# A change to a kernel

A Trainium2 kernel in raw Bass. Each change is traced through the code before it is run; then its result is given, and at the end why.

## The inputs

The reference program's inputs, by name, type and shape:

~~~text
x: float32 [8, 56, 256]
ctx_2048: float32 [8, 1500, 256]
mask_BxS2_bk0: bool [8, 1500]
L0_ffn_router_w: float32 [8, 256]
L0_ffn_down_w: float32 [8, 16, 256]
L0_ffn_up_w: float32 [8, 256, 16]
L1_ffn_router_w: float32 [16, 256]
L1_ffn_w_gate: float32 [16, 256, 176]
L1_ffn_w_up: float32 [16, 256, 176]
L1_ffn_w_down: float32 [16, 176, 256]
L1_ffn_sh_gate: float32 [256, 704]
L1_ffn_sh_up: float32 [256, 704]
L1_ffn_sh_down: float32 [704, 256]
L1_ffn_sh_gate_w: float32 [256, 1]
L2_xattn_Wq: float32 [256, 256]
L2_xattn_bq: float32 [256]
L2_xattn_Wkv: float32 [256, 512]
L2_xattn_bkv: float32 [512]
L2_xattn_Wp: float32 [256, 256]
L2_xattn_bp: float32 [256]
L2_ffn_router_w: float32 [8, 256]
L2_ffn_w1: float32 [8, 256, 64]
L2_ffn_w2: float32 [8, 64, 256]
L2_ffn_w3: float32 [8, 256, 64]
L3_xattn_wq: float32 [256, 2048]
L3_xattn_wk: float32 [256, 512]
L3_xattn_wv: float32 [256, 512]
L3_xattn_wo: float32 [2048, 256]
L3_xattn_wk_ctx: float32 [256, 512]
L3_xattn_wv_ctx: float32 [256, 512]
L3_xattn_q_norm_w: float32 [128]
L3_xattn_k_norm_w: float32 [128]
L3_ffn_gate_w: float32 [256, 16]
L3_ffn_w1: float32 [16, 256, 128]
L3_ffn_w2: float32 [16, 128, 256]
L3_ffn_w3: float32 [16, 256, 128]
L3_ffn_ws1: float32 [256, 256]
L3_ffn_ws2: float32 [256, 256]
L3_ffn_ws3: float32 [256, 256]
~~~

## The kernel

This version passes the check below. Parts that the changes do not touch are left out, as marked.

~~~python
from contextlib import ExitStack
import numpy as np
import concourse.bass as bass
from concourse import mybir
F32 = mybir.dt.float32
F32R = mybir.dt.float32r
BF16 = mybir.dt.bfloat16
FP16 = mybir.dt.float16
U8 = mybir.dt.uint8
U16 = mybir.dt.uint16
ALU = mybir.AluOpType
ACT = mybir.ActivationFunctionType
AX = mybir.AxisListType
B, S, D = 8, 56, 256
M = 1500
KC = D // 128
SLOT = 64
NT = B * SLOT // 128
TOK = NT * 128
CH = 125
NCH = M // CH
NB = 3
# ... lines 23 to 26 left out
class Signal:
    def __init__(self, sem):
        self.sem, self.base = sem, 0
    def at(self, n):
        return self.base + n
    def close(self, n):
        self.base += n
class Chain:
    def __init__(self, sem):
        self.sem, self.n = sem, 0
    def link(self, eng, ins):
        self.n = self.n + 1
        ins.then_inc(self.sem, 1)
        eng.wait_ge(self.sem, self.n)
class Core:
    pass
def signal(core, name):
    if name not in core.signals:
        core.signals[name] = Signal(core.ctx.enter_context(core.nc.semaphore(name)))
    return core.signals[name]
def open_core(nc, ctx, dram):
    core = Core()
    core.nc, core.ctx, core.dram, core.signals = nc, ctx, dram, {}
    def sb(name, shape, dt):
        return ctx.enter_context(nc.sbuf_tensor(name, shape, dt))
    core.x = sb("x_tok", [128, NT, D], F32)
    core.hn = sb("h_tok", [128, NT, D], F32)
    core.hT = sb("h_dim", [128, KC, TOK], F32)
    core.ident = sb("ident", [128, 128], F32)
    core.ident_b = sb("ident_b", [128, 128], BF16)
    core.halfneg = sb("halfneg", [128, 32], F32)
    core.pick = sb("pick", [128, 2], F32)
    core.dve = Chain(ctx.enter_context(nc.semaphore("dve_step")))
# ... lines 60 to 66 stand in the diff
            sp.dma_start(core.cT[:, k, b * M:(b + 1) * M],
                         core.dram["ctxT"][k * 128:(k + 1) * 128, b * M:(b + 1) * M]).then_inc(core.cT_loaded[t], 16)
def stage_start(core):
    nc, dram = core.nc, core.dram
    loaded = signal(core, "loaded")
    zeroed = signal(core, "zeroed")
    with nc.Block() as block:
        @block.sync
        def _(sp):
            sp.wait_ge(zeroed.sem, zeroed.at(1))
            for b in range(B):
                p = SLOT * (b % 2)
                sp.dma_start(core.x[p:p + S, b // 2, :], dram["x"][b]).then_inc(loaded.sem, 16)
            sp.dma_start(core.ident[:, :], dram["ident"]).then_inc(loaded.sem, 16)
            sp.dma_start(core.pick[:, :], dram["pick"]).then_inc(loaded.sem, 16)
            load_context(core, sp, 0)
            sp.wait_ge(loaded.sem, loaded.at(16 * (B + 2)))
        @block.vector
        def _(dve):
            dve.memset(core.x[:, :, :], 0.0).then_inc(zeroed.sem, 1)
            dve.memset(core.halfneg[:, :], -0.5).then_inc(zeroed.sem, 1)
            dve.wait_ge(loaded.sem, loaded.at(16 * (B + 2)))
# ... lines 89 to 95 stand in the diff
    with ExitStack() as st:
        stats = st.enter_context(nc.sbuf_tensor(f"ln_stats{normed.base}", [128, NT, 6], F32))
        mv = st.enter_context(nc.sbuf_tensor(f"ln_mv{normed.base}", [128, NT, 2], F32))
        ve = st.enter_context(nc.sbuf_tensor(f"ln_ve{normed.base}", [128, NT], F32))
# ... lines 100 to 109 stand in the diff
                last = dve.bn_stats(stats[:, t, :], core.x[:, t, :])
            core.dve.link(dve, last)
            for t in range(NT):
                last = dve.bn_aggr(mv[:, t, :], stats[:, t, :])
            core.dve.link(dve, last)
            dve.tensor_scalar(ve[:, :], mv[:, :, 1], EPS, None, ALU.add).then_inc(var_ready.sem, 1)
            dve.wait_ge(rstd_ready.sem, rstd_ready.at(1))
            for t in range(NT):
                dve.tensor_scalar(core.hn[:, t, :], core.x[:, t, :], mv[:, t, 0:1], rstd[:, t:t + 1],
                                  ALU.subtract, ALU.mult).then_inc(normed.sem, 1)
            dve.wait_ge(turned.sem, turned.at(1))
            dve.tensor_copy(core.hT[:, 0, :], ps[:, 0, :]).then_inc(hT_ready.sem, 1)
        @block.gpsimd
        def _(pool):
            pool.wait_ge(var_ready.sem, var_ready.at(1))
            pool.tensor_tensor(rstd[:, :], ve[:, :], core.halfneg[:, 0:NT], ALU.pow).then_inc(rstd_ready.sem, 1)
        @block.tensor
        def _(pe):
            for k in range(KC):
                for t in range(NT):
                    pe.wait_ge(normed.sem, normed.at(t + 1))
                    last = pe.transpose(ps[:, k, t * 128:(t + 1) * 128], core.hn[:, t, k * 128:(k + 1) * 128],
                                        core.ident[:, :])
                last.then_inc(turned.sem, 1)
        @block.scalar
        def _(act):
            act.wait_ge(turned.sem, turned.at(2))
            act.activation(core.hT[:, 1, :], ps[:, 1, :], ACT.Copy).then_inc(hT_ready.sem, 1)
    var_ready.close(1); rstd_ready.close(1); normed.close(NT); turned.close(KC); hT_ready.close(2)
def stage_memory_attention(core, first):
    nc, dram = core.nc, core.dram
    tag = "m0" if first else "m1"
    sig = {n: signal(core, n) for n in (
        "ctx_loaded", "ctxT_loaded", "mask_loaded", "mask_ready", "ma_scored", "ma_max", "ma_exp",
        "ma_turned", "ma_probs_dve", "ma_probs_act", "ma_read", "ma_added")}
    with ExitStack() as st:
# ... lines 146 to 160 left out
        block = st.enter_context(nc.Block())
        scale = float(D) ** -0.5
        W = M // NB
        @block.sync
# ... lines 165 to 170 stand in the diff
                src = dram["ctx"][b].rearrange("(n p c) d -> p n (c d)", n=NB, p=CH)
                dst = cN[:, b % 4, :, :].rearrange("p (n c) d -> p n (c d)", n=NB)
                for p in (slice(0, LONG), slice(LONG, CH)):
                    sp.dma_start(dst[p], src[p]).then_inc(core.cN_loaded[b % 4].sem, 16)
                if first and b in (1, 3):
                    load_context(core, sp, 2 + b // 2)
# ... lines 177 to 202 left out
        def _(act):
            for t in range(NT):
                act.wait_ge(sig["ma_max"].sem, sig["ma_max"].at(t + 1))
                if t >= 2:
                    act.wait_ge(sig["ma_turned"].sem, sig["ma_turned"].at(NB * (t - 1)))
                act.activation(probs[:, t % 2, :].rearrange("q (n c p) -> q n c p", n=NB, p=CH),
                               ps[:, t % 2, :, 0:W].rearrange("q n (p c) -> q n c p", p=CH),
                               ACT.Exp, bias=nmax[:, t:t + 1], scale=scale,
                               accum_out=zsum[:, t:t + 1]).then_inc(sig["ma_exp"].sem, 1)
                act.wait_ge(sig["ma_turned"].sem, sig["ma_turned"].at(NB * t + 2))
                if t >= 1:
                    act.wait_ge(sig["ma_read"].sem, sig["ma_read"].at(t))
                act.activation(probsT[:, 4:8, :], ps[0:CH, t % 2, 1, :].rearrange("p (c q) -> p c q", q=128),
                               ACT.Copy).then_inc(sig["ma_probs_act"].sem, 1)
# ... lines 217 to 283 left out
def stage_experts(core, tag, experts, top, chunks, gated, weighing, low=False, shared=None):
    nc, dram = core.nc, core.dram
    E = experts
    ER = E + (shared == "sigmoid")
    G = E + (shared is not None)
# ... lines 289 to 292 left out
    sig = {n: signal(core, n) for n in names}
    wsig = [signal(core, f"ex_weights_loaded{j}") for j in range(RING)]
    with ExitStack() as st:
        def sb(name, shape, dt):
            return st.enter_context(nc.sbuf_tensor(tag + name, shape, dt))
# ... lines 298 to 310 left out
        parts = sb("parts", [128, NT, 3, G], BF16)
# ... lines 312 to 318 left out
        if not low:
            hTp = sb("hTp", [128, 2, KC, TOK], F32R)
            wp = sb("wp", [128, 2, 2, HID], F32R)
        if low:
            hTb = sb("hTb", [128, KC, TOK], BF16)
            wb = sb("wb", [128, 2, 2 * KC * 128 + D], BF16)
# ... lines 325 to 332 stand in the diff
        @block.sync
        def _(sp):
            sp.dma_start(rw[:, :, :], dram[tag + "router"]).then_inc(sig["ex_router_loaded"].sem, 16)
            sp.dma_start(tri[:, :, :], dram[f"tri{E}"]).then_inc(sig["ex_router_loaded"].sem, 16)
            for c in range(chunks):
                if c >= RING:
                    sp.wait_ge(sig["ex_down"].sem, sig["ex_down"].at(c - RING + 1))
                load = wsig[c % RING]
                sp.dma_start(w[:, c % RING, :], dram[tag + "w"][c]).then_inc(load.sem, 16)
                sp.dma_start(rep[:, c % RING, :].bitcast(U16), dram[tag + "rep"][:, c * 128:(c + 1) * 128]).then_inc(load.sem, 16)
        def loaded(eng, c):
            eng.wait_ge(wsig[c % RING].sem, wsig[c % RING].at(32 * (c // RING + 1)))
        @block.vector
        def _(dve):
            link = lambda ins: core.dve.link(dve, ins)
            if low:
                dve.tensor_copy(hTb[:, :, :], core.hT[:, :, :]).then_inc(sig["ex_consts"].sem, 1)
# ... lines 350 to 355 left out
            dve.memset(a[:, :, :], 0.0).then_inc(sig["ex_consts"].sem, 1)
# ... lines 357 to 359 left out
                   .then_inc(sig["ex_consts"].sem, 1)
# ... lines 361 to 398 left out
            dve.tensor_copy(rest[:, :, :], gates[:, :, :]).then_inc(sig["ex_parts"].sem, 1)
            dve.wait_ge(sig["ex_gatesT"].sem, sig["ex_gatesT"].at(1))
            dve.tensor_copy(gT[:, :], gps).then_inc(sig["ex_gates"].sem, 1)
            for c in range(chunks):
# ... lines 403 to 413 left out
                src = hid if gated else sg
# ... lines 415 to 421 left out
        def _(act):
# ... lines 423 to 433 left out
            if shared == "sigmoid":
                act.activation(es1[:, :, :], sh[:, :, E:ER], ACT.Exp).then_inc(sig["ex_exp"].sem, 1)
            for c in range(chunks):
# ... lines 437 to 439 left out
                act.activation(sg[:, c % 2, :], psw[:, c % 2, 0, 0:B * S], ACT.Silu).then_inc(sig["ex_silu"].sem, 1)
                w_hi(c + 2)
        @block.tensor
        def _(pe):
            pe.wait_ge(sig["ex_router_loaded"].sem, sig["ex_router_loaded"].at(32))
            for t in range(NT):
                for k in range(KC):
# ... lines 447 to 462 stand in the diff
                    pe.wait_ge(sig["ex_cast"].sem, sig["ex_cast"].at(c + 1))
                else:
                    pe.wait_ge(sig["ex_lo"].sem, sig["ex_lo"].at(c + 1))
                for n in range(2 if gated else 1):
                    passes = [(k, x, y) for k in range(KC) for x, y in (PASSES[:1] if low else PASSES)]
                    for k, x, y in passes:
                        at = (n * KC + k) * 128
# ... lines 470 to 477 stand in the diff
                for t in range(NT):
# ... lines 479 to 488 stand in the diff
                 ("ex_gates", 1), ("ex_consts", 2), ("ex_hi", chunks * (not low)), ("ex_lo", chunks * (not low)),
                 ("ex_h_hi", 1 - low), ("ex_cast", chunks * low), ("ex_hidden", chunks),
                 ("ex_silu", chunks), ("ex_used", 1), ("ex_act", chunks), ("ex_down", chunks),
                 ("ex_router_loaded", 32)):
        sig[n].close(k)
# ... lines 494 to 498 left out
    e, _, i, s = EXPERTS[tag]
# ... lines 500 to 504 left out
TQ = B * S
# ... lines 506 to 517 left out
SLOTS = (0, 1, 2)
# ... lines 519 to 523 left out
def stage_keys(core):
    nc, dram = core.nc, core.dram
# ... lines 526 to 528 left out
    sig = {n: signal(core, n) for n in names}
# ... lines 530 to 532 left out
    with ExitStack() as st:
        sb = lambda n, s, d: st.enter_context(nc.sbuf_tensor("kv_" + n, s, d))
# ... lines 535 to 551 left out
        pt = st.enter_context(nc.psum_tensor("kv_pt", [128, 2, KC, 512], F32))
        queries = Queries(core, st)
        block = st.enter_context(nc.Block())
# ... lines 555 to 608 left out
            dve.wait_ge(sig["lin_w"].sem, sig["lin_w"].at(32))
# ... lines 610 to 644 left out
        def _(pool):
            def context_lo(q):
                if q < NG:
                    pool.wait_ge(sig["kv_c_hi"].sem, sig["kv_c_hi"].at(q + 1))
                    pool.tensor_tensor(cp[:, q % 2, 1, :, :], core.cT[:, :, q * QC * CH:(q + 1) * QC * CH],
                                       cp[:, q % 2, 0, :, :].bitcast(F32), ALU.subtract).then_inc(sig["kv_c_lo"].sem, 1)
            context_lo(0)
            context_lo(1)
            for q in range(NG):
                context_lo(q + 2)
                pool.wait_ge(sig["kv_scaled"].sem, sig["kv_scaled"].at(q + 1))
                if q >= 2:
                    pool.wait_ge(sig["kv_quantised"].sem, sig["kv_quantised"].at(q - 1))
                scale = spread(rs[:, q % 2, :].rearrange("p (c n) -> p c n", c=QC), 3, HD2)
                pool.tensor_tensor(k16[:, q % 2, :].rearrange("p (c n d) -> p c n d", c=QC, d=HD2),
                                   kv[:, q % 2, :, 0:D].rearrange("p c (n d) -> p c n d", d=HD2), scale, ALU.mult)\
                    .then_inc(sig["kv_rounded"].sem, 1)
# ... lines 662 to 666 left out
                        act.wait_ge(sig["made"].sem, sig["made"].at(QC * (q - 1)))
# ... lines 668 to 673 left out
                act.wait_ge(sig["made"].sem, sig["made"].at(n + 1))
# ... lines 675 to 694 left out
            pe.wait_ge(sig["lin_w"].sem, sig["lin_w"].at(32))
# ... lines 696 to 707 left out
                      .then_inc(sig["made"].sem, 1)
# ... lines 709 to 738 left out
    link = lambda ins: core.dve.link(eng, ins)
# ... lines 740 to 752 left out
    at = SLOT * (h % 2)
# ... lines 754 to 758 left out
class Queries:
    def __init__(self, core, st):
        self.core = core
        nc = core.nc
        names = ("q_w", "q_bias", "q_made", "q_ready", "q_turned", "q_copied", "q_stored")
        self.sig = {n: signal(core, n) for n in names}
        sb = lambda n, s, d: st.enter_context(nc.sbuf_tensor("q_" + n, s, d))
# ... lines 766 to 777 left out
        core, sig = self.core, self.sig
# ... lines 779 to 781 left out
        core, sig = self.core, self.sig
# ... lines 783 to 789 left out
        core, sig = self.core, self.sig
# ... lines 791 to 793 left out
    def made(self, pe):
        core, sig = self.core, self.sig
# ... lines 796 to 803 left out
        core, sig, q = self.core, self.sig, self.q
        link = lambda ins: core.dve.link(dve, ins)
# ... lines 806 to 816 left out
        core, sig = self.core, self.sig
# ... lines 818 to 824 left out
        sig = self.sig
# ... lines 826 to 830 left out
    def close(self):
        for n, k in (("q_w", 32), ("q_bias", 1), ("q_made", 1), ("q_ready", 1), ("q_turned", 1),
                     ("q_copied", 1), ("q_stored", 32)):
            self.sig[n].close(k)
# ... lines 835 to 845 left out
def stage_quantised_attention(core):
    nc, dram = core.nc, core.dram
    names = ("qa_scored", "qa_maxed", "qa_final", "qa_scored2", "qa_exped", "qa_rounded", "qa_pv", "qa_evac",
             "qa_const", "qa_minus", "qa_vmax", "qa_vscale", "qa_vready", "qa_svrow", "qa_wp")
    sem = {n: core.ctx.enter_context(nc.semaphore(n)) for n in names}
    aux, vload, stored, gathered = ([core.ctx.enter_context(nc.semaphore(f"qa_{n}{j}")) for j in range(2)]
                                    for n in ("aux", "vload", "stored", "gathered"))
    VC = NC2 // VPART
# ... lines 854 to 859 left out
    with ExitStack() as st:
        sb = lambda n, s, d: st.enter_context(nc.sbuf_tensor("qa_" + n, s, d))
# ... lines 862 to 875 left out
        pa = st.enter_context(nc.psum_tensor("qa_pa", [128, 3, 512], F32))
        pb = st.enter_context(nc.psum_tensor("qa_pb", [128, 4, 512], F32))
        pv = st.enter_context(nc.psum_tensor("qa_pv", [128, 512], F32))
        block = st.enter_context(nc.Block())
        def wait(eng, name, value):
            if value > 0:
                eng.wait_ge(sem[name], value)
# ... lines 883 to 968 left out
        def _(pool):
# ... lines 970 to 972 left out
            def values(pair, part):
# ... lines 974 to 978 left out
                src = vst[0:CH, j, at:at + VC, :].rearrange("p c (e d) -> p c e d", d=HD2)
# ... lines 980 to 1081 left out
        def _(dve):
# ... lines 1083 to 1100 left out
            for n, (kind, h, t, col) in enumerate(units):
# ... lines 1102 to 1109 left out
                else:
                    src = pa[0:1, SLOTS[n % 3], 0:TQ]
# ... lines 1112 to 1149 left out
def stage_project(core):
    nc = core.nc
    made, added = signal(core, "made"), signal(core, "pj_added")
    with ExitStack() as st:
        ps = st.enter_context(nc.psum_tensor("pj_ps", [128, NT, 512], F32))
        block = st.enter_context(nc.Block())
        @block.tensor
        def _(pe):
            for t in range(NT):
                for k in range(KC):
                    pe.matmul(ps[:, t, 0:D], core.oT[:, k, t * 128:(t + 1) * 128], core.wp[:, k, :], start=(k == 0),
                              stop=False)
                pe.matmul(ps[:, t, 0:D], core.ones_p[:, :], core.bp_3[:, :], start=False, stop=True).then_inc(made.sem, 1)
        @block.vector
        def _(dve):
            for t in range(NT):
                dve.wait_ge(made.sem, made.at(t + 1))
                dve.tensor_tensor(core.x[:, t, :], ps[:, t, 0:D], core.x[:, t, :], ALU.add).then_inc(added.sem, 1)
    made.close(NT); added.close(NT)
HG, KG, HDG = 16, 4, 128
HALF = HDG // 2
QW, KW = HG * HDG, KG * HDG
PAIR = 2 * S
CB = NCH // 4
NB = 3
BANK = NCH * CH // NB
UNITS = HG // 2
RMS_EPS = 1e-6
def stage_grouped_inputs(core):
    nc, dram = core.nc, core.dram
    names = ("lin_w", "ahead", "gi_tables", "made", "copied", "gi_v_made", "squared", "var_ready", "rstd_ready", "normed",
             "gi_rotated", "turned", "gi_out", "gi_v_out", "stored_once")
    sig = {n: signal(core, n) for n in names}
    HA = HG + KG
    with ExitStack() as st:
        sb = lambda n, s, d: st.enter_context(nc.sbuf_tensor("gi_" + n, s, d))
# ... lines 1186 to 1190 left out
        raw = sb("raw", [128, 2, HA, HDG], F32)
        var = sb("var", [128, HA], F32)
        rstd = sb("rstd", [128, HA], F32)
        n_ = sb("n", [128, HA, 2, HALF], F32)
# ... lines 1195 to 1200 stand in the diff
        block = st.enter_context(nc.Block())
        kinds = ((0, 0, HG), (1, HG, HA))
        @block.sync
# ... lines 1204 to 1209 stand in the diff
                    sp.dma_start(dram["v_self"][2 * t + j], v[SLOT * j:SLOT * j + S, t, :])\
                      .then_inc(sig["stored_once"].sem, 16)
            sp.wait_ge(sig["stored_once"].sem, sig["stored_once"].at(16 * 2 * NT))
# ... lines 1213 to 1226 left out
                last.then_inc(sig["made"].sem, 1)
# ... lines 1228 to 1236 left out
                pe.wait_ge(sig["gi_rotated"].sem, sig["gi_rotated"].at(t + 1))
# ... lines 1238 to 1240 left out
                        pe.wait_ge(sig["gi_out"].sem, sig["gi_out"].at(n - 1))
# ... lines 1242 to 1247 left out
        def _(act):
            def square(t):
                act.wait_ge(sig["made"].sem, sig["made"].at(t + 1))
                if t >= 2:
                    act.wait_ge(sig["normed"].sem, sig["normed"].at(t - 1))
                act.activation(raw[:, t % 2, :, :], ps[:, :, :], ACT.Copy).then_inc(sig["copied"].sem, 1)
                if t >= 1:
                    act.wait_ge(sig["var_ready"].sem, sig["var_ready"].at(t))
                act.wait_ge(sig["copied"].sem, sig["copied"].at(t + 1))
# ... lines 1257 to 1262 stand in the diff
                    square(t + 1)
                for c in range(HA // 4):
                    n = t * (HA // 4) + c
                    act.wait_ge(sig["turned"].sem, sig["turned"].at(n + 1))
                    for j in range(2):
                        src = pt[:, n % 2, :].rearrange("p (h b s) -> p b h s", h=4, b=2)[:, j, :, 0:S]
                        dst = core.qT[:, 2 * t + j, 4 * c:4 * c + 4, :] if c < HG // 4 else core.kT[:, 2 * t + j, :, :]
                        ins = act.activation(dst, src, ACT.Copy)
                    ins.then_inc(sig["gi_out"].sem, 1)
        @block.gpsimd
        def _(pool):
            for t in range(NT):
                pool.wait_ge(sig["var_ready"].sem, sig["var_ready"].at(t + 1))
                pool.tensor_tensor(rstd[:, :], var[:, :], core.halfneg[:, 0:HA], ALU.pow)\
                    .then_inc(sig["rstd_ready"].sem, 1)
        @block.vector
        def _(dve):
            link = lambda ins: core.dve.link(dve, ins)
            dve.wait_ge(sig["lin_w"].sem, sig["lin_w"].at(32))
            for i in range(2):
                for f in range(2):
                    for a in range(2):
                        ins = dve.tensor_tensor(by[:, i, f, a, :], norm_w[:, i, a * HALF:(a + 1) * HALF],
# ... lines 1286 to 1299 stand in the diff
                    for a in range(2):
                        ins = dve.tensor_tensor(r[:, lo:hi, a, :], n_[:, lo:hi, a, :],
                                                spread(by[:, i, 0, a, :], 1, hi - lo), ALU.mult)
                        ins = dve.tensor_tensor(tmp[:, lo:hi, a, :], n_[:, lo:hi, 1 - a, :],
                                                spread(by[:, i, 1, 1 - a, :], 1, hi - lo), ALU.mult)
                link(ins)
# ... lines 1306 to 1311 stand in the diff
                 ("gi_out", steps), ("gi_v_out", NT), ("stored_once", 16 * 2 * NT)):
# ... lines 1313 to 1331 stand in the diff
        V = sb("V", [CH, NCH + 1, KW], F32)
        ss = sb("ss", [CH, 2, KG], F32)
        rstd = sb("rstd", [CH, 2, KG], F32)
        kn = sb("kn", [CH, 3, KG, HDG + 1], F32)
# ... lines 1336 to 1352 left out
        block = st.enter_context(nc.Block())
# ... lines 1354 to 1356 left out
        def wait(eng, name, value):
            if not (isinstance(value, int) and value <= 0):
                eng.wait_ge(sem[name], value)
# ... lines 1360 to 1371 left out
            return core.qT[:, bass.ds(b, 1), :, :].rearrange("p o h s -> p (o h) s")
        def own_in(b):
# ... lines 1374 to 1385 stand in the diff
                                 src[bass.ds(b, 1), :, :, n * CB * CH:(n + 1) * CB * CH].rearrange("o p k m -> (o p) k m"))\
                      .then_inc(sem[f"ga_ct{n % 2}"], 16)
                wait(sp, "ga_pv", KG * b)
                sp.dma_start(V[0:S, NCH, :], dram["v_self"][bass.ds(b, 1)].rearrange("o s n -> (o s) n"))\
                  .then_inc(sem["ga_vself"], 16)
            run(sp, body)
        @block.gpsimd
        def _(pool):
            def k_lo(b, c):
                wait(pool, "ga_k_hi", NCH * b + c + 1)
                pool.tensor_tensor(keys_at(1, c), kf[:, c % 2, :, :], keys_at(0, c), ALU.subtract)\
                    .then_inc(sem["ga_k_lo"], 1)
            def body(b, last_batch):
                for c in range(NCH):
                    wait(pool, "ga_summed", NCH * b + c + 1)
                    pool.tensor_tensor(rstd[:, c % 2, :], ss[:, c % 2, :], core.halfneg[0:CH, 0:KG], ALU.pow)\
                        .then_inc(sem["ga_rstd"], 1)
                    if c >= 2:
                        k_lo(b, c - 2)
                k_lo(b, NCH - 2)
                k_lo(b, NCH - 1)
# ... lines 1407 to 1414 stand in the diff
                if i == 1:
                    if c < 2:
                        wait(pe, "ga_probs_dve", 2 * (UNITS * b - 2 + c) + 2)
                    wait(pe, "ga_v_out", n - 1)
                else:
# ... lines 1420 to 1423 left out
                    wait(pe, "ga_normed", n - 2)
# ... lines 1425 to 1430 left out
                last.then_inc(sem[("ga_made", "ga_v_made")[i]], 1)
            def turn_keys(b, c):
                wait(pe, "ga_normed", NCH * b + c + 1)
                wait(pe, "ga_k_out", NCH * b + c - 1)
                if c < 2:
                    wait(pe, "ga_probs_act", UNITS * b - 1 + c)
                for h in range(KG):
                    last = pe.transpose(ps[:, c % 2, 2, h * 128:h * 128 + CH], kn[:, c % 3, h, 0:HDG],
                                        core.ident[0:CH, 0:CH])
                last.then_inc(sem["ga_turned_k"], 1)
            def pair_of_heads(x, u):
# ... lines 1442 to 1447 stand in the diff
                    wait(pe, "ga_exped", 2 * UNITS * b)
                for u in range(first, first + count, 4):
                    n = min(4, first + count - u)
# ... lines 1451 to 1501 left out
            def body(b, last_batch):
                first, second = range(6), range(6, NCH + 1)
# ... lines 1504 to 1537 left out
                products(b, KG - 1, first)
                products(b, KG - 1, second)
# ... lines 1540 to 1555 stand in the diff
                   .then_inc(sem["ga_ct_lo"], 1)
            def k_out(b, c):
                wait(dve, "ga_turned_k", NCH * b + c + 1)
                wait(dve, "ga_k_lo", NCH * b + c - 1)
                dve.tensor_scalar(kf[:, c % 2, :, :],
                                  ps[:, c % 2, 2, :].rearrange("p (h n) -> p h n", h=KG)[:, :, 0:CH],
                                  kw[:, :], None, ALU.mult).then_inc(sem["ga_k_out"], 1)
            def own_top(b, first, count):
                wait(dve, "ga_own_scored", 2 * b + 1 + int(first > 0))
# ... lines 1565 to 1578 left out
            def scaled(b, u):
                m = UNITS * b + u
                wait(dve, "ga_exped", 2 * m + 2)
                dve.tensor_reduce(zs[:, u % 2:u % 2 + 1], z[:, u % 2, :], AX.X, ALU.add).then_inc(sem["ga_rz"], 1)
# ... lines 1583 to 1585 left out
                wait(dve, "ga_own_turned", KG * b + u // 2 - 1)
                dve.tensor_scalar(own_probs[:, u % 4, :], own_e[:, u % 2, :], rz[:, u % 2:u % 2 + 1], None, ALU.mult)
# ... lines 1588 to 1595 stand in the diff
                        wait(dve, "ga_own_hi", 2 * (b + 1))
                        dve.tensor_tensor(qb[:, 1, :, :], queries(b), qb[:, 0, :, :], ALU.subtract)\
                           .then_inc(sem["ga_own"], 1)
                        dve.tensor_tensor(Ko[:, 1, :, :], own_in(b), Ko[:, 0, :, :], ALU.subtract).then_inc(sem["ga_own"], 1)
                    if c % CB == 1 and c // CB < 3:
                        ct_lo(b, c // CB + 1)
                    wait(dve, "ga_squared", n + 1)
                    dve.tensor_reduce(ss[:, c % 2, :], sq[:, c % 3, :, :], AX.X, ALU.add).then_inc(sem["ga_summed"], 1)
                    if c >= 2:
                        k_out(b, c - 2)
                    wait(dve, "ga_rstd", n + 1)
                    dve.tensor_tensor(kn[:, c % 3, :, 0:HDG], k_bank(c).rearrange("p (h d) -> p h d", h=KG),
                                      spread(rstd[:, c % 2, :], 2, HDG), ALU.mult).then_inc(sem["ga_normed"], 1)
# ... lines 1609 to 1631 left out
        def _(act):
# ... lines 1633 to 1641 left out
            def ct_hi(b, n):
                wait(act, f"ga_ct{n % 2}", 16 * (2 * b + n // 2 + 1))
                wait(act, "ga_v_made", NCH * b + CB * (n - 1))
                act.activation(ctp[:, n % 2, 0, :, :], ct[:, n % 2, :, :], ACT.Copy).then_inc(sem["ga_ct_hi"], 1)
            def k_hi(b, c):
                wait(act, "ga_k_out", NCH * b + c + 1)
                act.activation(keys_at(0, c), kf[:, c % 2, :, :], ACT.Copy).then_inc(sem["ga_k_hi"], 1)
            def square(b, c):
                n = NCH * b + c
                wait(act, "ga_made", n + 1)
                wait(act, "ga_turned_k", n - 2)
                act.activation(sq[:, c % 3, :, 0:HDG], k_bank(c).rearrange("p (h d) -> p h d", h=KG),
                               ACT.Square).then_inc(sem["ga_squared"], 1)
            def v_out(b, c):
                wait(act, "ga_v_made", NCH * b + c + 1)
                if c == 0:
# ... lines 1658 to 1665 stand in the diff
                        act.activation(qb[:, 0, :, :], queries(b), ACT.Copy).then_inc(sem["ga_own_hi"], 1)
                        act.activation(Ko[:, 0, :, :], own_in(b), ACT.Copy).then_inc(sem["ga_own_hi"], 1)
                    if c % CB == 1 and c // CB < 3:
                        ct_hi(b, c // CB + 1)
# ... lines 1670 to 1680 left out
                for u in range(UNITS):
# ... lines 1682 to 1697 left out
                    def out_of(k):
# ... lines 1699 to 1701 left out
                        act.activation(core.qT[:, bass.ds(b, 1), 4 * k:4 * k + 4, :].rearrange("p o h s -> p (o h) s"),
                                       out.rearrange("p (h s) -> p h s", h=4), ACT.Copy).then_inc(sem["ga_o_out"], 1)
# ... lines 1704 to 1707 left out
                    if u == UNITS - 1:
                        out_of(k)
# ... lines 1710 to 1728 stand in the diff
                last.then_inc(sig["made"].sem, 1)
        @block.vector
        def _(dve):
            for t in range(NT):
                dve.wait_ge(sig["made"].sem, sig["made"].at(t + 1))
                for j in range(2):
# ... lines 1735 to 1741 stand in the diff
    with nc.Block() as block:
        @block.sync
        def _(sp):
            for b in range(B):
                p = SLOT * (b % 2)
                sp.dma_start(core.dram["out"][b], core.x[p:p + S, b // 2, :]).then_inc(stored.sem, 16)
            sp.wait_ge(stored.sem, stored.at(16 * B))
    stored.close(16 * B)
def build(nc, dram):
    with ExitStack() as ctx:
        core = open_core(nc, ctx, dram)
        core.cT_loaded = [ctx.enter_context(nc.semaphore(f"ctxT_loaded{j}")) for j in range(NT)]
        core.cN_loaded = [Signal(ctx.enter_context(nc.semaphore(f"ctx_loaded{j}"))) for j in range(4)]
# ... lines 1755 to 1757 left out
        dram["att"] = nc.dram_tensor("att_dram", (H2, 128, TQ), F32, kind="Internal").ap()
        dram["v_rows"] = nc.dram_tensor("v_dram", (CH, KEYS // CH, D), F32, kind="Internal").ap()
# ... lines 1760 to 1766 stand in the diff
            stage_experts(core, "L0", 8, 2, chunks_of("L0"), False, "softmax")
        def layer2(core):
            stage_norm(core)
# ... lines 1770 to 1779 left out
        with ExitStack() as low:
            core.vmax = low.enter_context(nc.sbuf_tensor("vmax", [128, D], F32))
            with ExitStack() as early:
                core.cT = early.enter_context(nc.sbuf_tensor("ctxT", [128, KC, B * M], F32))
# ... lines 1784 to 1790 left out
            core.kload = [ctx.enter_context(nc.semaphore(f"keys_loaded{j}")) for j in range(2 * KBUF)]
            core.qload = [ctx.enter_context(nc.semaphore(f"queries_loaded{j}")) for j in range(QBUF)]
# ... lines 1793 to 1795 left out
            core.bp_3 = low.enter_context(nc.sbuf_tensor("p_b_3", [3, D], BF16))
            core.ones_p = low.enter_context(nc.sbuf_tensor("p_ones", [3, 128], BF16))
            core.oT = low.enter_context(nc.sbuf_tensor("p_oT", [128, KC, TOK], F32))
            layer4(core)
# ... lines 1800 to 1805 stand in the diff
            @block.sync
            def _(sp):
                for dst, name in ((core.wq, "L3_wq"), (core.wk, "L3_wk"), (core.wv, "L3_wv")):
                    sp.dma_start(dst[:, :, :], dram[name]).then_inc(signal(core, "ahead").sem, 16)
# ... lines 1810 to 1834 left out
        e, _, per, sh = EXPERTS[tag]
# ... lines 1836 to 1891 left out
    dram = {k[3:]: nc.dram_tensor(k, v.shape, mybir.dt.from_np(v.dtype), kind="ExternalInput").ap()
            for k, v in arrays.items()}
# ... lines 1894 to 1896 left out
~~~

## The check

Each version is built for the chip and then run in the instruction-level simulator with its race detector on. The run must end, and the outputs must be finite and agree with the reference within bounds. A version can fail by a data race, a semaphore race, a deadlock, NaN or inf, wrong values, a read of memory that it has not written, or a refusal by the build. The simulator fills memory that was never written with NaN and refuses most reads of bytes that still belong to an earlier tile.

## Change 1, to the kernel above

~~~diff
--- before.py
+++ after.py
@@ -60,7 +60,7 @@
     core.act = Chain(ctx.enter_context(nc.semaphore("act_step")))
     core.pool = Chain(ctx.enter_context(nc.semaphore("pool_step")))
     return core
-LONG = 112
+LONG = 120
 def load_context(core, sp, t):
     for b in range(2 * t, 2 * t + 2):
         for k in range(KC):
@@ -89,7 +89,7 @@
             dve.tensor_copy(core.ident_b[:, :], core.ident[:, :]).then_inc(zeroed.sem, 1)
     loaded.close(16 * (B + 2))
     zeroed.close(3)
-def stage_norm(core, first=False):
+def stage_norm(core):
     nc = core.nc
     var_ready, rstd_ready = signal(core, "var_ready"), signal(core, "rstd_ready")
     normed, turned, hT_ready = signal(core, "normed"), signal(core, "turned"), signal(core, "hT_ready")
@@ -100,10 +100,6 @@
         rstd = st.enter_context(nc.sbuf_tensor(f"ln_rstd{normed.base}", [128, NT], F32))
         ps = st.enter_context(nc.psum_tensor(f"ln_ps{normed.base}", [128, KC, TOK], F32))
         block = st.enter_context(nc.Block())
-        @block.sync
-        def _(sp):
-            if first:
-                load_context(core, sp, 1)
         @block.vector
         def _(dve):
             for t in range(NT):
@@ -165,6 +161,8 @@
         def _(sp):
             sp.dma_start(mask_u8[:, :], dram["mask"]).then_inc(sig["mask_loaded"].sem, 16)
             sp.dma_start(selF[:, :, :], dram["batch_sel"]).then_inc(sig["mask_loaded"].sem, 16)
+            if first:
+                load_context(core, sp, 1)
             for b in range(B):
                 if b >= 4:
                     sp.wait_ge(sig["ma_read"].sem, sig["ma_read"].at((b - 4) // 2 + 1))
@@ -325,8 +323,8 @@
             wd = sb("wd", [128, 2, D], F32)
         psw = st.enter_context(nc.psum_tensor(tag + "psw", [128, 2, 3, 512], F32))
         psy = st.enter_context(nc.psum_tensor(tag + "psy", [128, NT, D], F32))
-        logits = psw[:, 0, 0, 0:NT * ER].rearrange("p (t e) -> p t e", t=NT)
-        gps = psw[0:3 * G, 1, 0, 0:TOK // 2].bitcast(BF16)
+        logits = psw[:, 0, 2, 0:NT * ER].rearrange("p (t e) -> p t e", t=NT)
+        gps = psw[0:3 * G, 1, 2, 0:TOK // 2].bitcast(BF16)
         block = st.enter_context(nc.Block())
         def tok(ap):
             return ap.rearrange("p (b s) -> p b s", s=SLOT)[:, :, 0:S]
@@ -447,16 +445,8 @@
                     last = pe.matmul(logits[:, t, :], core.hT[:, k, t * 128:(t + 1) * 128], rw[:, k, :],
                                      start=(k == 0), stop=(k == KC - 1))
             last.then_inc(sig["ex_logits"].sem, 1)
-            pe.wait_ge(sig["ex_parts"].sem, sig["ex_parts"].at(1))
-            for t in range(NT):
-                last = pe.transpose(gps[:, t * 128:(t + 1) * 128],
-                                    parts[:, t, :, :].rearrange("p n g -> p (n g)"), core.ident_b[:, :])
-            last.then_inc(sig["ex_gatesT"].sem, 1)
-            pe.wait_ge(sig["ex_consts"].sem, sig["ex_consts"].at(2))
-            def hidden(c):
+            def hidden_of(c):
                 loaded(pe, c)
-                if c == 0:
-                    pe.wait_ge(sig["ex_gates"].sem, sig["ex_gates"].at(1))
                 if c >= 2:
                     pe.wait_ge(sig["ex_act"].sem, sig["ex_act"].at(c - 1))
                 if low:
@@ -470,8 +460,24 @@
                         wt, hT = (wb[:, c % 2, :], hTb) if low else (wp[:, c % 2, x, :], hTp[:, y, :, :])
                         pe.matmul(psw[:, c % 2, n, 0:B * S], wt[:, at:at + 128], tok(hT[:, k, :]),
                                   start=((k, x, y) == passes[0]), stop=((k, x, y) == passes[-1]))
+            def gates_of(c):
+                if c == 0:
+                    pe.wait_ge(sig["ex_gates"].sem, sig["ex_gates"].at(1))
                 pe.matmul(psw[:, c % 2, 2, 0:B * S], rep[:, c % RING, :], tok(gT[:, :]),
                           start=True, stop=True).then_inc(sig["ex_hidden"].sem, 1)
+            if not low:
+                for c in range(min(2, chunks)):
+                    hidden_of(c)
+            pe.wait_ge(sig["ex_parts"].sem, sig["ex_parts"].at(1))
+            for t in range(NT):
+                last = pe.transpose(gps[:, t * 128:(t + 1) * 128],
+                                    parts[:, t, :, :].rearrange("p n g -> p (n g)"), core.ident_b[:, :])
+            last.then_inc(sig["ex_gatesT"].sem, 1)
+            pe.wait_ge(sig["ex_consts"].sem, sig["ex_consts"].at(2))
+            for c in range(min(2, chunks)):
+                if low:
+                    hidden_of(c)
+                gates_of(c)
             def down(c):
                 pe.wait_ge(sig["ex_act"].sem, sig["ex_act"].at(c + 1))
                 wt = wd[:, c % 2, :] if low else w[:, c % RING, WID - D:WID]
@@ -479,10 +485,10 @@
                     last = pe.matmul(psy[:, t, :], a[:, c % 2, t * 128:(t + 1) * 128], wt,
                                      start=(c == 0 and t % 2 == 0), stop=(c == chunks - 1), skip_group_check=True)
                 last.then_inc(sig["ex_down"].sem, 1)
-            hidden(0)
             for c in range(chunks):
-                if c + 1 < chunks:
-                    hidden(c + 1)
+                if 2 <= c + 1 < chunks:
+                    hidden_of(c + 1)
+                    gates_of(c + 1)
                 down(c)
     two = 1 + (shared == "sigmoid")
     for n, k in (("ex_logits", 1), ("ex_shift", two), ("ex_exp", two), ("ex_parts", 1), ("ex_gatesT", 1),
@@ -1195,6 +1201,8 @@
         rot = sb("rot", [128, 2, HA, 2, HALF], F32)
         tmp = sb("tmp", [128, HA, 2, HALF], F32)
         v = sb("v", [128, NT, KW], F32)
+        w_raw = sb("w_raw", [128, 2, KC, KW], F32)
+        raw_loaded = signal(core, "ex_weights_loaded0")
         ps = st.enter_context(nc.psum_tensor("gi_ps", [128, HA, HDG], F32))
         pv = st.enter_context(nc.psum_tensor("gi_pv", [128, 512], F32))
         pt = st.enter_context(nc.psum_tensor("gi_pt", [128, 2, 512], F32))
@@ -1204,6 +1212,10 @@
         def _(sp):
             for dst, name in ((norm_w, "L3_norm"), (turn, "L3_turn")):
                 sp.dma_start(dst[:, :, :], dram[name]).then_inc(sig["lin_w"].sem, 16)
+            for n, name in enumerate(("L3_wk_ctx", "L3_wv_ctx")):
+                sp.dma_start(w_raw[:, n, :, :], dram[name]).then_inc(raw_loaded.sem, 16)
+            src = dram["ctxT"].rearrange("(k p) (b m) -> b p k m", p=128, b=B)
+            sp.dma_start(core.ga_ct[:, 0, :, :], src[0, :, :, 0:CB * CH]).then_inc(core.ga_ahead["ga_ct0"], 16)
             for t in range(NT):
                 sp.wait_ge(sig["gi_v_out"].sem, sig["gi_v_out"].at(t + 1))
                 for j in range(2):
@@ -1257,6 +1269,8 @@
                 act.activation(sq[:, :, :], raw[:, t % 2, :, :], ACT.Square).then_inc(sig["squared"].sem, 1)
                 act.wait_ge(sig["gi_v_made"].sem, sig["gi_v_made"].at(t + 1))
                 act.activation(v[:, t, :], pv[:, :], ACT.Copy).then_inc(sig["gi_v_out"].sem, 1)
+            act.wait_ge(core.ga_ahead["ga_ct0"], 16)
+            act.activation(core.ga_ctp[:, 0, 0, :, :], core.ga_ct[:, 0, :, :], ACT.Copy).then_inc(core.ga_ahead["ga_ct_hi"], 1)
             square(0)
             for t in range(NT):
                 if t + 1 < NT:
@@ -1286,14 +1300,24 @@
                                                 turn[:, f, :], ALU.mult)
             ins.then_inc(sig["gi_tables"].sem, 1)
             dve.wait_ge(sig["gi_tables"].sem, sig["gi_tables"].at(1))
-            for t in range(NT):
+            dve.wait_ge(raw_loaded.sem, raw_loaded.at(32))
+            for n in range(2):
+                link(dve.tensor_copy(core.ga_w[:, 0, n, :, :], w_raw[:, n, :, :]))
+                link(dve.tensor_tensor(core.ga_w[:, 1, n, :, :], w_raw[:, n, :, :], core.ga_w[:, 0, n, :, :], ALU.subtract))
+            dve.wait_ge(core.ga_ahead["ga_ct_hi"], 1)
+            dve.tensor_tensor(core.ga_ctp[:, 0, 1, :, :], core.ga_ct[:, 0, :, :], core.ga_ctp[:, 0, 0, :, :], ALU.subtract)\
+               .then_inc(core.ga_ahead["ga_ct_lo"], 1)
+            def variance(t):
                 dve.wait_ge(sig["squared"].sem, sig["squared"].at(t + 1))
                 link(dve.tensor_reduce(var[:, :], sq[:, :, :], AX.X, ALU.add))
-                link(dve.tensor_scalar(var[:, :], var[:, :], 1.0 / HDG, RMS_EPS, ALU.mult, ALU.add))
-                dve.tensor_copy(tmp[:, 0, 0, 0:1], var[:, 0:1]).then_inc(sig["var_ready"].sem, 1)
+                dve.tensor_scalar(var[:, :], var[:, :], 1.0 / HDG, RMS_EPS, ALU.mult, ALU.add)                   .then_inc(sig["var_ready"].sem, 1)
+            variance(0)
+            for t in range(NT):
                 dve.wait_ge(sig["rstd_ready"].sem, sig["rstd_ready"].at(t + 1))
                 dve.tensor_tensor(n_[:, :, :, :].rearrange("p h a d -> p h (a d)"), raw[:, t % 2, :, :],
                                   spread(rstd[:, :], 2, HDG), ALU.mult).then_inc(sig["normed"].sem, 1)
+                if t + 1 < NT:
+                    variance(t + 1)
                 dve.wait_ge(sig["normed"].sem, sig["normed"].at(t + 1))
                 r = rot[:, t % 2, :, :, :]
                 for i, lo, hi in kinds:
@@ -1306,6 +1330,7 @@
                 dve.tensor_tensor(r[:, :, 0, :], r[:, :, 0, :], tmp[:, :, 0, :], ALU.subtract)
                 link(dve.tensor_tensor(r[:, :, 1, :], r[:, :, 1, :], tmp[:, :, 1, :], ALU.add))
                 dve.tensor_copy(n_[:, 0, 0, 0:1], r[:, 0, 0, 0:1]).then_inc(sig["gi_rotated"].sem, 1)
+    raw_loaded.close(32)
     steps = NT * (HA // 4)
     for n, k in (("lin_w", 32), ("ahead", 48), ("gi_tables", 1), ("made", NT), ("copied", NT), ("gi_v_made", NT), ("squared", NT),
                  ("var_ready", NT), ("rstd_ready", NT), ("normed", NT), ("gi_rotated", NT), ("turned", steps),
@@ -1313,19 +1338,17 @@
         sig[n].close(k)
 def stage_grouped_attention(core):
     nc, dram = core.nc, core.dram
-    names = ("ga_const", "ga_loaded", "ga_ct0", "ga_ct1", "ga_vself", "ga_made", "ga_v_made", "ga_squared", "ga_summed",
-             "ga_rstd", "ga_normed", "ga_turned_k", "ga_k_out", "ga_k_hi", "ga_k_lo", "ga_ct_hi", "ga_ct_lo", "ga_own_hi", "ga_v_out",
+    names = ("ga_const", "ga_loaded", "ga_vself", "ga_made", "ga_v_made", "ga_squared", "ga_summed",
+             "ga_rstd", "ga_normed", "ga_turned_k", "ga_k_out", "ga_k_hi", "ga_k_lo", "ga_own_hi", "ga_v_out",
              "ga_own", "ga_own_scored", "ga_scored", "ga_bmax", "ga_rmax", "ga_max", "ga_exped", "ga_rz", "ga_scaled", "ga_turned",
              "ga_probs_dve", "ga_probs_act", "ga_own_turned", "ga_own_out", "ga_pv", "ga_o_out")
     sem = {n: core.ctx.enter_context(nc.semaphore(n)) for n in names}
+    sem.update(core.ga_ahead)
     scale = HDG ** -0.5
     with ExitStack() as st:
         sb = lambda n, s, d: st.enter_context(nc.sbuf_tensor("ga_" + n, s, d))
-        w = sb("w", [128, 2, 2, KC, KW], F32R)
+        w, ct, ctp = core.ga_w, core.ga_ct, core.ga_ctp
         kw = sb("kw", [128, 1], F32)
-        ct = sb("ct", [128, 2, KC, CB * CH], F32)
-        w_raw = (core.hn[:, :, :].rearrange("p (k a) d -> p k (a d)", k=KC), core.hT[:, :, :])
-        ctp = sb("ctp", [128, 2, 2, KC, CB * CH], F32R)
         K = sb("K", [128, 2, KG, NCH * CH], F32R)
         Ko = sb("Ko", [128, 2, KG, S], F32R)
         kf = core.hT[:, :, 0:KG * CH].rearrange("p c (h n) -> p c h n", n=CH)
@@ -1374,12 +1397,10 @@
             return core.kT[:, bass.ds(b, 1), :, :].rearrange("p o h n -> p (o h) n")
         @block.sync
         def _(sp):
-            sp.dma_start(w_raw[0], dram["L3_wk_ctx"]).then_inc(sem["ga_loaded"], 16)
-            sp.dma_start(w_raw[1], dram["L3_wv_ctx"]).then_inc(sem["ga_loaded"], 16)
             sp.dma_start(kw[:, :], dram["L3_k_norm"]).then_inc(sem["ga_loaded"], 16)
             sp.dma_start(later_f, dram["causal"]).then_inc(sem["ga_loaded"], 16)
             def body(b, last_batch):
-                for n in range(4):
+                for n in range(int(isinstance(b, int) and b == 0), 4):
                     wait(sp, "ga_ct_lo", 4 * b + n - 1)
                     src = dram["ctxT"].rearrange("(k p) (b m) -> b p k m", p=128, b=B)
                     sp.dma_start(ct[:, n % 2, :, :],
@@ -1407,8 +1428,6 @@
             run(pool, body)
         @block.tensor
         def _(pe):
-            pe.wait_ge(sem["ga_loaded"], 64)
-            pe.wait_ge(sem["ga_const"], 8)
             def make(b, c, i):
                 n = NCH * b + c
                 wait(pe, "ga_ct_lo", 4 * b + c // CB + 1)
@@ -1442,6 +1461,8 @@
                 return qb[:, x, 2 * u:2 * u + 2, :].rearrange("p h s -> p (h s)")
             def own_scores(b, first, count):
                 if first == 0:
+                    if isinstance(b, int) and b == 0:
+                        wait(pe, "ga_const", 4)
                     wait(pe, "ga_own", 2 * (b + 1))
                     wait(pe, "ga_o_out", KG * b)
                 else:
@@ -1540,16 +1561,12 @@
             run(pe, body)
         @block.vector
         def _(dve):
-            dve.wait_ge(sem["ga_loaded"], 64)
+            dve.wait_ge(sem["ga_loaded"], 32)
             dve.tensor_copy(later[:, :, :], spread(later_f[:, 0:S], 1, UNITS // 2)).then_inc(sem["ga_const"], 1)
             dve.tensor_copy(same[:, :], later_f[:, S:S + PAIR]).then_inc(sem["ga_const"], 1)
-            for n in range(2):
-                dve.tensor_copy(w[:, 0, n, :, :], w_raw[n]).then_inc(sem["ga_const"], 1)
             dve.tensor_scalar(kw[:, :], kw[:, :], HDG ** 0.5, None, ALU.mult).then_inc(sem["ga_const"], 1)
             dve.memset(sq[:, :, :, HDG:HDG + 1], RMS_EPS * HDG).then_inc(sem["ga_const"], 1)
-            dve.wait_ge(sem["ga_const"], 6)
-            for n in range(2):
-                dve.tensor_tensor(w[:, 1, n, :, :], w_raw[n], w[:, 0, n, :, :], ALU.subtract).then_inc(sem["ga_const"], 1)
+            dve.wait_ge(sem["ga_const"], 4)
             def ct_lo(b, n):
                 wait(dve, "ga_ct_hi", 4 * b + n + 1)
                 dve.tensor_tensor(ctp[:, n % 2, 1, :, :], ct[:, n % 2, :, :], ctp[:, n % 2, 0, :, :], ALU.subtract)\
@@ -1588,8 +1605,6 @@
                 dve.tensor_scalar(probs[:, u % 2, :, :], probs[:, u % 2, :, :],
                                   rz[:, u % 2:u % 2 + 1], None, ALU.mult).then_inc(sem["ga_scaled"], 1)
             def body(b, last_batch):
-                if isinstance(b, int) and b == 0:
-                    ct_lo(b, 0)
                 for c in range(NCH):
                     n = NCH * b + c
                     if c == 3:
@@ -1658,8 +1673,6 @@
                     wait(act, "ga_pv", KG * b)
                 act.activation(V[:, c, :], v_bank(c), ACT.Copy).then_inc(sem["ga_v_out"], 1)
             def body(b, last_batch):
-                if isinstance(b, int) and b == 0:
-                    ct_hi(b, 0)
                 for c in range(NCH):
                     if c == 2:
                         wait(act, "ga_scored", NB * UNITS * b)
@@ -1710,19 +1723,24 @@
             run(act, body)
 def stage_grouped_project(core):
     nc, dram = core.nc, core.dram
-    sig = {n: signal(core, n) for n in ("lin_w", "made", "gi_out")}
+    sig = {n: signal(core, n) for n in ("made", "gi_out")}
+    loaded = [signal(core, f"ex_weights_loaded{j}") for j in range(4)]
+    part = HG // 4
     with ExitStack() as st:
         wo = st.enter_context(nc.sbuf_tensor("gp_wo", [128, HG, D], F32))
         ps = st.enter_context(nc.psum_tensor("gp_ps", [128, NT, 512], F32))
         block = st.enter_context(nc.Block())
         @block.sync
         def _(sp):
-            sp.dma_start(wo[:, :, :], dram["L3_wo"]).then_inc(sig["lin_w"].sem, 16)
+            for j in range(4):
+                sp.dma_start(wo[:, j * part:(j + 1) * part, :], dram["L3_wo"][:, j * part:(j + 1) * part, :])\
+                  .then_inc(loaded[j].sem, 16)
         @block.tensor
         def _(pe):
-            pe.wait_ge(sig["lin_w"].sem, sig["lin_w"].at(16))
             for t in range(NT):
                 for h in range(HG):
+                    if t == 0 and h % part == 0:
+                        pe.wait_ge(loaded[h // part].sem, loaded[h // part].at(16))
                     for j in range(2):
                         last = pe.matmul(ps[SLOT * j:SLOT * j + S, t, 0:D], core.qT[:, 2 * t + j, h, :], wo[:, h, :],
                                          start=(h == 0), stop=(h == HG - 1))
@@ -1735,7 +1753,9 @@
                     rows = slice(SLOT * j, SLOT * j + S)
                     ins = dve.tensor_tensor(core.x[rows, t, :], ps[rows, t, 0:D], core.x[rows, t, :], ALU.add)
                 ins.then_inc(sig["gi_out"].sem, 1)
-    sig["lin_w"].close(16); sig["made"].close(NT); sig["gi_out"].close(NT)
+    for j in range(4):
+        loaded[j].close(16)
+    sig["made"].close(NT); sig["gi_out"].close(NT)
 def stage_end(core):
     nc = core.nc
     stored = signal(core, "stored")
@@ -1760,7 +1780,7 @@
         dram["v_self"] = nc.dram_tensor("v_self", (B, S, KW), F32, kind="Internal").ap()
         dram["q_parts"] = nc.dram_tensor("q_dram", (2, D, TQ), F32, kind="Internal").ap()
         def layer0(core):
-            stage_norm(core, True)
+            stage_norm(core)
             stage_memory_attention(core, True)
         def layer1(core):
             stage_norm(core)
@@ -1800,6 +1820,10 @@
         late, late_w = ExitStack(), ExitStack()
         core.qT = late.enter_context(nc.sbuf_tensor("q_heads", [128, B, HG, S], F32))
         core.kT = late.enter_context(nc.sbuf_tensor("own_keys", [128, B, KG, S], F32))
+        core.ga_w = late.enter_context(nc.sbuf_tensor("ga_w", [128, 2, 2, KC, KW], F32R))
+        core.ga_ct = late.enter_context(nc.sbuf_tensor("ga_ct", [128, 2, KC, CB * CH], F32))
+        core.ga_ctp = late.enter_context(nc.sbuf_tensor("ga_ctp", [128, 2, 2, KC, CB * CH], F32R))
+        core.ga_ahead = {n: ctx.enter_context(nc.semaphore(n)) for n in ("ga_ct0", "ga_ct1", "ga_ct_hi", "ga_ct_lo")}
         core.wq, core.wk, core.wv = (late_w.enter_context(nc.sbuf_tensor("L3_" + n, [128, KC, m], F32))
                                      for n, m in (("wq", QW), ("wk", KW), ("wv", KW)))
         with nc.Block() as block:
~~~

### Trace

1. The diff, in order.
 - `LONG` goes 112 to 120. It splits the ctx load into partitions 0-119 and 120-124.
 - `stage_norm` loses `first` and its sync block; `load_context(core, sp, 1)` moves into memory attention.
 - Experts: `logits` moves to bank `psw[:,0,2]` and `gps` to `psw[:,1,2]`. `hidden` splits into `hidden_of` and `gates_of`. For `not low`, up to two `hidden_of` calls precede the gate transposes.
 - Grouped inputs: new `w_raw`, early loads, the split of `ga_w`, the first context part in `ga_ct`/`ga_ctp`, and `variance(t)` run one tile ahead.
 - Grouped attention: those buffers and four semaphores come from `core`; `ga_loaded` totals 32, `ga_const` 4; the PE waits move.
 - Grouped project: `wo` in four loads on `ex_weights_loaded0..3`. `lin_w` is dropped there.
 - `build`: three allocations in `late`, and `ga_ahead`.

2. `LONG`. The slices `(0, LONG)` and `(LONG, CH)` are 120 and 5 partitions and cover 125. There are still two DMAs of 16 per batch on `core.cN_loaded[b % 4]`. Full counts are unchanged, and the Trainium skill says 16 per DMA holds whatever number of engines carries data. Closed.

3. Context load. `cT_loaded[1]` is still raised once, by 2*KC = 4 DMAs. The call sits before the `for b` loop, so no `ma_read` wait stands in front of it. The first `sp.wait_ge` on `ma_read` is at b = 4, and loads 2 and 3 go at b = 1 and 3. The only visible `stage_norm(core, True)` is edited to match. Nothing closes a cycle.

4. Experts, banks. Each `psw` bank is 512 fp32, so `[0,2]` and `[1,2]` are separate from hidden banks `[c,0]` and `[c,1]`. Could `hidden_of(0)` or `(1)` collide with a reader of logits or gps? It writes banks `[0,0..1]` and `[1,0..1]` only, so neither its accesses nor its start flags reach them. `gates_of(0)` overwrites logits, and `gates_of(1)` overwrites gps. Both follow `ex_gates.at(1)`, raised by `dve.tensor_copy(gT[:, :], gps)`, which follows `ex_parts` and so the gate arithmetic. Bank reuse is closed.

5. Experts, ordering. Is `hTp` complete when `hidden_of(0)` reads it, now that the PE has not yet passed `ex_consts.at(2)`? The remaining wait is `ex_lo.at(c + 1)`. `ex_consts` closes at 2: for `low` the `hTb` copy and the `a` memset; for `not low` the memset and the increment ending near line 360, which is thus the likely low half of `hTp`. The writer of `ex_lo` is left out. The vector function is printed with six lines missing just before the memset and no gpsimd function is visible in this stage. If `ex_lo` comes from the vector queue after line 360, it carries the low half. The Trainium skill calls ScalarE and VectorE queues strict FIFO, so an `ex_lo` increment issued later stands behind the `hTp` write. Left as a reservation: the issuing lines are unseen.

6. Experts, deadlock. For `not low`, the PE now needs `ex_lo` 1, and 2 where there are two chunks or more, before it gives `ex_gatesT`. On the ACT side `w_hi(c + 2)` closes each loop trip, so chunks 0 and 1 have to be split before the loop, where no printed wait depends on `ex_gatesT`. The matching vector calls must come before `dve.wait_ge(sig["ex_gatesT"]...)`; their place is unseen, and nothing printed contradicts it. For `low`, `hidden_of` still follows `ex_consts.at(2)`. Chunks: c = 0 issues `down(0)` only; c = 1 issues 2, then `down(1)`; the last issues `down` alone. `ex_hidden` is raised once per chunk.

7. Grouped inputs, one tile ahead. `variance(0)` signals `var_ready` 1. In trip 0 the vector engine waits `rstd_ready` 1, writes `n_`, then runs `variance(1)`, which waits `squared` 2. ACT issues `square(1)` at the top of its trip 0, before any `turned` wait. It needs `made` 2. Must the PE project tile 1 before it waits for `gi_rotated` 1? ACT already waited `made` 2 before draining tile 0's five groups, while the PE needs `gi_out.at(n - 1)` to go past two `pt` banks. The old order would therefore have hung unless projection of t+1 came first. Last trip: t = 3 skips `variance`. No cycle.

8. `var`, `rstd`, `sq`. `variance(t+1)` overwrites `var` after `rstd_ready` t+1, so Pool's read is done. Pool rewrites `rstd` after `var_ready` t+2. Is the `n_` read of `rstd` done by then, given that the `normed` wait now comes later? The increment belongs to the `tensor_scalar` behind `n_` and a linked reduce on one in-order vector queue; the FIFO statement covers it. `square(t)` reuses `sq` after `var_ready.at(t)`, behind the linked reduce. The `normed.at(t + 1)` wait still precedes the first read of `n_`. The dropped copy into `tmp` fed no reader.

9. First context part. DMA raises `ga_ct0` to 16; ACT waits 16, writes high, raises `ga_ct_hi` to 1; DVE waits 1, writes low, raises `ga_ct_lo` to 1. In attention, b = 0 starts at n = 1: its wait value is 0 and is skipped. n = 1 lands in `ct[:,1]`, and n = 2 waits `ga_ct_lo` 1. `ct_hi(0,2)` waits `ga_ct0` 32, which is the early load plus this one. `ct_lo(0,1)` waits `ga_ct_hi` 2. `make(0,0,·)` waits `ga_ct_lo` 1. Counts agree, and the removed `ct_hi(b, 0)` and `ct_lo(b, 0)` are the ones done early.

10. `ga_w`. Both raw loads total 32 on `raw_loaded`, waited in full. The copy is linked before the subtract that reads it. Shapes are [128, 2, 512] on both sides, in SBUF. `raw_loaded.close(32)` comes before project's `at(16)`.

11. Attention constants. `ga_loaded` gets two DMAs, 32. `ga_const` gets two copies, `kw` and the `sq` memset, 4; the PE wait is 4. PE now starts `make` before those four, so ACT can write `sq[..., 0:HDG]` while DVE sets column `HDG`; the elements are disjoint. DVE itself waits 4 before reading either. The storage of `later_f` is left out; it cannot have been in `hn` or `hT`, since both were then wholly `w_raw`. Whether an early ACT write reaches it is unseen.

12. Space. Visible tensors in grouped inputs: `late` 28,672 + 7,168 + 16,384 + 6,000 + 12,000; wq/wk/wv 24,576; `raw` 20,480, `sq` 10,240, `n_` 10,240, `rot` 20,480, `tmp` 10,240, `v` 8,192, `w_raw` 8,192; small tables about 3,700; core about 13,200. That is near 199,800 of about 212,992. `sq` and the tables are inferred sizes. The gap is over 12 KiB; the totals of stages with left-out tensors cannot be formed.

13. Project. `wo` part j has its own semaphore and is waited at h = 0, 4, 8, 12 of t = 0; later tiles follow on the same queue. `lin_w` is closed only by inputs at 32, matching its two loads.

14. Weighing. No printed line shows a fault. The riskiest new access is `hidden_of(0)` reading `hTp` before `ex_consts.at(2)`; it rests on `pe.wait_ge(sig["ex_lo"].sem, sig["ex_lo"].at(c + 1))`, with its vector order unseen. Second is the early start of attention against `later_f`. The forecast is a pass, with a race as the likeliest alternative.

Verdict before the run: it passes the check (chance of passing: 73 in 100).

### Result

The version failed with a data race.

~~~text
RaceCondition: Single-core race (core 0)
WRITE(gi_n) without proper synchronization with prior op WRITE(gi_n) which is DVE instruction #1993, but this WRITE is only synchronized with DVE instructions through #1992.
Prior Instruction I-21170 : DVE TensorCopy wait:S[dve_step]>=270 out=[dt.float32@gi_n_set:[[2560, 128], [1, 1]]] in=[dt.float32@gi_rot_set:[[5120, 128], [1, 1]]]  update:S[gi_rotated]++1
Current Instruction I-21172 : DVE TensorTensor wait:S[rstd_ready]>=9 out=[dt.float32@gi_n_set:[[2560, 128], [1, 2560]]] in=[dt.float32@gi_raw_set+2560:[[5120, 128], [1, 2560]], dt.float32@gi_rstd_set:[[20, 128], [1, 20], [0, 128]]] op=AluOpType.mult  update:S[normed]++1
~~~

## Trying a fix

The message sets two vector writes of `gi_n` against each other: prior #1993, the one-column `tensor_copy` into `n_` that raises `gi_rotated`, and the `n_` product of the next trip, which waits `rstd_ready` >= 9 and is ordered only through #1992. Before the change, the linked reduce of the next tile stood between them, and its wait covered the copy. Now `variance(t + 1)` and its link run before the rotation, so that trip's last link precedes the copy, and `rstd_ready` answers a `var_ready` raised earlier still. A repair must make the vector engine wait for the copy's own increment. Waiting for `gi_rotated` at t before trip t's product does that and keeps the variance one tile ahead. The printed `var`, `rstd`, `tmp` and `rot` reuses keep an ordering.

~~~diff
--- before.py
+++ after.py
@@ -1314,4 +1314,6 @@
             variance(0)
             for t in range(NT):
+                if t >= 1:
+                    dve.wait_ge(sig["gi_rotated"].sem, sig["gi_rotated"].at(t))
                 dve.wait_ge(sig["rstd_ready"].sem, sig["rstd_ready"].at(t + 1))
                 dve.tensor_tensor(n_[:, :, :, :].rearrange("p h a d -> p h (a d)"), raw[:, t % 2, :, :],
~~~

Trip t waits for exactly the t increments of the earlier trips, all issued before it on the same queue, so the wait adds no cycle, count or memory and orders both writes of `n_`. The remaining risk is a second fault behind this one: grouped attention now starts its PE work before the constants are ready, and the storage of `later_f` is left out. That keeps the chance well below certainty. Chance of passing: 77 in 100.

The patched version passed the check.

The run bears out the missing wait and shows no second fault in the simulator; the patched version was not run on a chip. The patch cures the fault: trip t's `n_` product now follows the earlier trip's signal copy by a counted wait, and `variance(t + 1)` stays one tile ahead. The text before the run says that a repair must wait for the copy's own increment; that is too strict, since a wait for a vector instruction issued after the copy would cover it too, as the link of the next tile's reduce did before the change. That nothing reaches `later_f` early rests on left-out lines.

## Why change 1 failed

The rule is the message's: a vector write needs a semaphore wait or an explicit drain that covers an earlier vector write to the same bytes, and queue order alone does not count. In the version before the change, the `dve_step` waits of the linked `tensor_reduce` and `tensor_scalar` supplied it.

The chip's outcome is unclear. If the copy landed last, it would spoil one element of `n_` per partition. The Trainium skill's page "VectorE: DVE Perf Modes" says that the DRAIN does not make a same-engine read-after-write safe; that does not decide the case of two writes.

The trace in hindsight. Step 8 went wrong. It followed `var`, `rstd`, `sq` and the reads of `n_`, and noted that the dropped copy into `tmp` "fed no reader". It never listed the writers of `n_`. The other signal copy, `dve.tensor_copy(n_[:, 0, 0, 0:1], r[:, 0, 0, 0:1])`, is printed as context in the same diff. Step 14's "No printed line shows a fault" is therefore false as well.

Step 13's "closed only by inputs" is not shown: `stage_keys` waits on `lin_w` too, and the lines that would close it there are left out. The order of `hTp` in step 5 also rests on left-out lines; the patched version keeps them and passes in the simulator.

The byte sum of step 12 recounts correctly.

To carry over. When linked work is moved ahead in a loop, list every write left between the old place and the next trip's first write on that engine, one-element signal copies included, and for each whose bytes the next trip writes again find the wait that now covers it.
